# A change to a kernel

A Trainium2 kernel in raw Bass. Each change is traced through the code before it is run; then its result is given, and at the end why.

## The inputs

From the reference program:

~~~python
kernel_name = 'mk_prb_d1_jaxref_r8_6e9a6e'
~~~

The reference program's inputs, by name, type and shape:

~~~text
L0_attn_x: float32 [16, 256, 256]
L0_attn_wq: float32 [256, 256]
L0_attn_wk: float32 [256, 256]
L0_attn_wv: float32 [256, 256]
L0_attn_wo: float32 [256, 256]
L0_attn_fq1_w: float32 [16, 16]
L0_attn_fq1_b: float32 [16]
L0_attn_fq2_w: float32 [16, 16]
L0_attn_fq2_b: float32 [16]
L0_attn_fk1_w: float32 [16, 16]
L0_attn_fk1_b: float32 [16]
L0_attn_fk2_w: float32 [16, 16]
L0_attn_fk2_b: float32 [16]
L0_attn_norm_w: float32 [16]
L0_ffn_router_w: float32 [8, 256]
L0_ffn_gate_w: float32 [8, 512, 256]
L0_ffn_up_w: float32 [8, 512, 256]
L0_ffn_down_w: float32 [8, 256, 512]
~~~

## The kernel

This version passes the check below. Parts that the changes do not touch are left out, as marked.

~~~python
from contextlib import ExitStack
import concourse.bass as bass
from concourse import mybir
from concourse.alu_op_type import AluOpType as ALU
F32 = mybir.dt.float32
F32R = mybir.dt.float32r
BF16 = mybir.dt.bfloat16
I32 = mybir.dt.int32
U32 = mybir.dt.uint32
ACT = mybir.ActivationFunctionType
X_AXIS = mybir.AxisListType.X
P = 128
NT = 4096
D = 256
KC = D // P
BLK = 512
NBLK = NT // BLK
TT = BLK // P
DK = 16
HH = P // DK
PAIRS = HH // 2
NE = 8
NI = 512
IC = NI // P
TOP_P = 0.9
LN_EPS = 1e-5
RMS_EPS = 1e-5
AUG = D + NE
FT = 256
SUB = FT // P
MAX_TILES = NT // FT
WE = KC * NI * 2 + IC * D
PIECES = 4
PW = WE // PIECES
NGROUP = 2 * 2 * PAIRS
NS = 2
LAG = 2
DMA = 16
def group(i):
    return i // (2 * PAIRS), i // PAIRS % 2, i % PAIRS
class Chain:
    def __init__(self, eng, sem, base=None):
        self.eng, self.sem, self.base, self.n = eng, sem, base, 0
    def link(self, ins):
        ins.then_inc(self.sem, 1)
        self.n += 1
        self.eng.wait_ge(self.sem, self.n if self.base is None else self.base + self.n)
class TileCounts:
    def __init__(self, eng, n_tiles):
        self.eng, self.n_tiles = eng, n_tiles
        self.present = eng.alloc_register("tiles_of_expert")
        self.following = eng.alloc_register("tiles_of_next")
        self.load_next(0)
        self.step()
    def load_next(self, e):
        n = self.eng.value_load(self.n_tiles[0:1, bass.ds(e, 1)], min_val=1, max_val=MAX_TILES)
        self.eng.reg_mov(self.following, n)
    def now(self):
        return self.eng.snap(self.present, min_val=1, max_val=MAX_TILES)
    def step(self):
        self.eng.reg_mov(self.present, self.following)
def build(nc, x, wqk_nat, small, wvr, wo, wffn, out):
    ctx = ExitStack()
    with ctx:
        def sb(name, shape, dt=F32):
            return ctx.enter_context(nc.sbuf_tensor(name, shape, dt))
        def ps(name, shape, dt=F32):
            return ctx.enter_context(nc.psum_tensor(name, shape, dt))
        def sem(name):
            return ctx.enter_context(nc.semaphore(name))
        x_blk = x.rearrange("(s t p) d -> s p t d", t=TT, p=P)
        out_blk = out.rearrange("(s t p) d -> s p t d", t=TT, p=P)
        table = nc.dram_tensor("gather_table", [NT, AUG], F32, kind="Internal").ap()
# ... lines 74 to 78 left out
        before = sb("before", [P, P], BF16)
# ... lines 80 to 94 left out
        wo_lo = sb("wo_lo", [P, KC, D], F32R)
        feat = sb("feat", [P, 4, P])
        w_raw = sb("w_raw", [P, WE])
        w_hi = [sb(f"w_hi{i}", [P, WE], F32R) for i in range(2)]
        w_lo = [sb(f"w_lo{i}", [P, WE], F32R) for i in range(2)]
        base = sb("base", [P, TT + 1, NE])
        from_end = sb("from_end", [P, TT])
        tile_no = sb("tile_no", [P, TT])
        idx_acc = sb("idx_acc", [P, NE, 2, NT // P])
        idx_all = sb("idx_all", [P, NE * (NT // P)], U32)
        n_tiles = sb("n_tiles", [1, NE + 1], I32)
        ph1 = ExitStack()
        def sb1(name, shape, dt=F32):
            return ph1.enter_context(nc.sbuf_tensor(name, shape, dt))
        xa = sb1("xa", [P, TT, D])
# ... lines 110 to 124 left out
        kz = sb1("kz", [P, 2, 2, BLK])
        kf = sb1("kf", [P, 2, 2, P])
        k_tok = sb1("k_tok", [P, 2, 2, P])
        kv = sb1("kv", [P, 2, 2, P])
        vz = sb1("vz", [P, TT, 2 * PAIRS, 4, DK])
        s_sb = sb1("s_sb", [P, NS, 4, P])
# ... lines 131 to 155 left out
        ph2 = ctx.enter_context(ExitStack())
        def sb2(name, shape, dt=F32):
            return ph2.enter_context(nc.sbuf_tensor(name, shape, dt))
        idx_f = sb2("idx_f", [P, NE, NT // P])
        cnt_i = sb2("cnt_i", [1, NE], I32)
        xg = sb2("xg", [P, SUB, AUG])
        g_idx = sb2("g_idx", [P, SUB], U32)
        s_idx = sb2("s_idx", [P, SUB], U32)
        gT_hi = sb2("gT_hi", [P, KC, FT], F32R)
        gT_lo = sb2("gT_lo", [P, KC, FT], F32R)
        sg = sb2("sg", [P, IC, FT])
        h = sb2("h", [P, IC, FT])
        h_hi = sb2("h_hi", [P, IC, FT], F32R)
        h_lo = sb2("h_lo", [P, IC, FT], F32R)
        ybuf = sb2("ybuf", [P, SUB, D])
        w_tok = sb2("w_tok", [P, (NE * MAX_TILES + 1) * SUB * NE])
        A = [ps(f"A{i}", [P, 512]) for i in range(4)]
        S = [ps(f"S{i}", [P, 512]) for i in range(2)]
        k_banks = [(A[0], A[2]), (A[3], A[0])]
        q_banks = [(A[1], A[3]), (A[2], A[1])]
# ... lines 176 to 181 left out
        scores_banks = S
        O = [ps(f"O{i}", [P, 512]) for i in range(2)]
# ... lines 184 to 202 left out
        def bank_gu(ic):
            return (A[1], A[2], A[3], S[0])[ic]
# ... lines 205 to 216 left out
            def first_half(s, first, more):
                if not first:
                    sp.wait_ge(y_ok, 2 * s)
                    sp.dma_start(xr[:, :, :], x_blk[s - 1]).then_inc(xr_in, DMA)
                sp.wait_ge(w_ok, s + 1)
                sp.dma_start(table_blk[s], xna[:, :, :]).then_inc(table_in, DMA)
                if not first:
                    sp.wait_ge(y_ok, 2 * s + 2)
                    sp.dma_start(out_blk[s - 1], yout[:, :, :]).then_inc(yout_free, DMA)
                if more:
                    sp.wait_ge(xn_ok, s + 2)
                    sp.dma_start(xa[:, :, :], x_blk[s + 2]).then_inc(x_in, DMA)
            def next_weights(e):
                sp.wait_ge(wsplit, PIECES * e)
                sp.dma_start(w_raw[:, :], wffn[e]).then_inc(w_in, DMA)
# ... lines 232 to 282 left out
            def first_keys(s, half):
                pool.wait_ge(qk_ok, 6 * s + (2, 6)[half])
                first = [kz[:, half, par, :].rearrange("p (b c m) -> p b c m", b=2, c=2)[:, :, 0, :]
                         for par in range(2)]
                g.tensor_tensor(kf[:, half, :, :], first[0], first[1], ALU.add).then_inc(kf_ok, 1)
            def outputs_low(s, half):
                pool.wait_ge(onhi_ok, 2 * s + half + 1)
                g.tensor_tensor(on_lo[:, half, :], on[:, half, :], on_hi[:, half, :].bitcast(F32),
                                ALU.subtract).then_inc(onlo_ok, 1)
            def low_piece(par, c0):
                whi = w_hi[par][:, bass.ds(c0, PW)]
                g.tensor_tensor(w_lo[par][:, bass.ds(c0, PW)], w_raw[:, bass.ds(c0, PW)], whi.bitcast(F32),
                                ALU.subtract).then_inc(wsplit, 1)
            def add_rows():
                for sub in range(SUB):
                    pool.indirect_dma_start(
                        out=out, out_offset=bass.IndirectOffsetOnAxis(ap=s_idx[:, sub:sub + 1], axis=0),
                        in_=ybuf[:, sub, :], in_offset=None, compute_op=ALU.add).then_inc(scattered, DMA)
            def add_zeros(n):
                if n == 0:
                    pool.wait_ge(xn_ok, NBLK)
                    pool.wait_ge(yout_free, 2 * DMA)
                    g.iota(s_idx[:, :], pattern=[[P, SUB]], base=0, channel_multiplier=1).then_inc(pool_step, 1)
                    g.memset(ybuf[:, :, :], 0.0).then_inc(pool_step, 1)
                    pool.wait_ge(pool_step, 13)
                else:
                    pool.wait_ge(scattered, n * (SUB * DMA))
                add_rows()
            def first_half(s, first, last):
                if not first:
                    outputs_low(s - 1, 1)
                first_keys(s, 1)
                if last:
                    for piece in range(PIECES):
                        pool.wait_ge(whi_ok, piece + 1)
                        low_piece(0, piece * PW)
                    add_zeros(0)
            def second_half(s, last):
                if not last:
                    first_keys(s + 1, 0)
                outputs_low(s, 0)
# ... lines 324 to 336 left out
            def link(ins):
                ins.then_inc(pool_step, 1)
                pool.wait_ge(pool_step, pool.snap(step) + 1)
                pool.reg_add(step, step, 1)
                pool.sem_inc(pool_gate, 1)
# ... lines 342 to 350 left out
            def gather(col):
                n = pool.snap(done)
                pool.wait_ge(xg_free, n + 1)
                pool.wait_ge(wt_ok, n + 1)
                pool.sem_inc(pool_gate, 1)
                link(g.tensor_copy(g_idx[:, :], idx_all[:, bass.ds(col, SUB)]))
                for sub in range(SUB):
                    pool.indirect_dma_start(
                        out=xg[:, sub, :], out_offset=None, in_=table,
                        in_offset=bass.IndirectOffsetOnAxis(ap=g_idx[:, sub:sub + 1], axis=0)).then_inc(gathered, DMA)
            def scatter():
                pool.wait_ge(yout_free, DMA * (NBLK + 1))
                n = pool.snap(done)
                pool.wait_ge(ya_ok, n + 1)
                pool.wait_ge(yd_ok, n + 1)
                pool.wait_ge(scattered, (n + 1) * (SUB * DMA))
                pool.sem_inc(pool_gate, 1)
                link(g.tensor_copy(s_idx[:, :], idx_all[:, bass.ds(pool.snap(col2, min_val=0, max_val=NE * (NT // P) - SUB), SUB)]))
                add_rows()
# ... lines 370 to 413 left out
        def _(act):
            a = nc.scalar
            a.preload_act_table_set("natural_log_exp_and_others")
            def token_rstd(s):
                act.wait_ge(var_ok, s + 1)
                a.activation(ln_x[:, :], var_eps[:, :], ACT.Ln).then_inc(ln_x_ok, 1)
                act.wait_ge(ln_x_ok, s + 1)
                a.activation(rstd_x[:, :], ln_x[:, :], ACT.Exp, scale=-0.5).then_inc(rs0_ok, 1)
            def head_rstd(s, half):
                act.wait_ge(ms_ps, 2 * s + half + 1)
                a.activation(ln_o[:, half, :], ms_bank[:, :], ACT.Ln, bias=eps[:, 0:1]).then_inc(ln_o_ok, 1)
                act.wait_ge(ln_o_ok, 2 * s + half + 1)
                a.activation(rstd_o[:, half, :], ln_o[:, half, :], ACT.Exp, scale=-0.5).then_inc(ro_ok, 1)
            def heads_hi(s, half):
                act.wait_ge(on_ok, 2 * s + half + 1)
                a.activation(on_hi[:, half, :], on[:, half, :], ACT.Copy).then_inc(onhi_ok, 1)
            def front(s, banks=xt_banks):
                for c in range(KC):
                    act.wait_ge(xt_ps, KC * s + c + 1)
                    a.activation(xT_hi[:, c, :], banks[c][:, :], ACT.Copy).then_inc(xhi_ok, 1)
            def one_hot_tokens(s):
                act.wait_ge(slot_ok, s + 1)
                a.activation(oh_rhs[:, :, 0, :], oh_hi[:, :, :], ACT.Copy, scale=part[:, 0:1])
                for t in range(TT):
                    e = slice(t * NE, (t + 1) * NE)
                    last = a.activation(oh_rhs[:, e, 1, :], oh_hi[:, e, :], ACT.Copy, scale=tile_no[:, t:t + 1])
                last.then_inc(oh_ok, 1)
            def keys2(s, half):
                act.wait_ge(proj_ps, 4 * s + (1, 4)[half])
                for par in range(2):
                    a.activation(t2k[:, half, par, :], k_banks[half][1][:, :], ACT.Identity, bias=parity_b[:, par:par + 1],
                                 scale=parity[:, par:par + 1]).then_inc(t2_ok, 1)
            def queries2(s, half):
                act.wait_ge(proj_ps, 4 * s + half + 2)
                a.activation(t2q[:, half, :], q_banks[half][1][:, :], ACT.Identity, bias=bq2[:, 0:1],
                             scale=DK ** -0.5).then_inc(t2_ok, 1)
            def high_piece(par, c0):
                a.activation(w_hi[par][:, bass.ds(c0, PW)], w_raw[:, bass.ds(c0, PW)], ACT.Copy).then_inc(whi_ok, 1)
            def values_out(s, t):
                act.wait_ge(v_ps, TT * s + (1, 3, 2, 4)[t])
                a.activation(vz[:, t, :, 0:4:3, :], values_banks[t][:, 0:D].rearrange("p (g e d) -> p g e d", e=2, d=DK),
                             ACT.Copy).then_inc(v_ok, 1)
            def keys_by_token(s, half):
                act.wait_ge(kt_ps, 2 * s + half + 1)
                a.activation(k_tok[:, half, :, :].rearrange("p b m -> p (b m)"), kt_banks[half][:, 0:2 * P],
                             ACT.Copy).then_inc(kt_ok, 1)
            def squares(s, half):
                act.wait_ge(pv_ps, NGROUP * s + NGROUP // 2 * (half + 1))
                a.activation(sq[:, half, :], O[half][:, :], ACT.Square).then_inc(sq_ok, 1)
            def first_half(s, first, last):
                if not first:
                    squares(s - 1, 1)
                values_out(s, 0)
                values_out(s, 2)
                if not first:
                    head_rstd(s - 1, 1)
                    heads_hi(s - 1, 1)
                values_out(s, 1)
                values_out(s, 3)
                keys_by_token(s, 0)
                act.wait_ge(ls_ok, s + 1)
                a.activation(ex[:, :, :], ls[:, :, :], ACT.Exp).then_inc(ex_ok, 1)
                if not last:
                    token_rstd(s + 1)
                if not first:
                    one_hot_tokens(s - 1)
                queries2(s, 1)
                keys2(s, 1)
                if last:
                    act.wait_ge(w_in, DMA)
                    for piece in range(PIECES):
                        high_piece(0, piece * PW)
                keys_by_token(s, 1)
                squares(s, 0)
            def second_half(s, last):
                if not last:
                    front(s + 1)
                head_rstd(s, 0)
                if not last:
                    keys2(s + 1, 0)
                    queries2(s + 1, 0)
                heads_hi(s, 0)
# ... lines 496 to 521 left out
            def tokens_hi(n):
                act.wait_ge(xg_free, n + 2)
                a.activation(gT_hi[:, :, :].rearrange("p c t -> p (c t)"), A[0][:, :], ACT.Copy).then_inc(ghi_ok, 1)
# ... lines 525 to 535 left out
                    def next_weights():
                        act.wait_ge(yd_ok, act.snap(done) + 2)
                        act.wait_ge(w_in, (ep * 2 + (par + 2)) * DMA)
                        act.sem_inc(act_gate, 1)
# ... lines 540 to 567 left out
        def _(dve):
# ... lines 569 to 571 left out
            def norm_stats(s, chain):
                dve.wait_ge(x_in, DMA * s + DMA)
                for t in range(TT):
                    last = v.bn_stats(stats[:, t, :], xa[:, t, :])
                chain.link(last)
                dve.sem_inc(dve_gate, 1)
                for t in range(TT):
                    last = v.bn_aggr(mv[:, t, :], stats[:, t, :])
                chain.link(last)
                v.tensor_scalar(var_eps[:, :], mv[:, :, 1], LN_EPS, None, ALU.add).then_inc(var_ok, 1)
            def norm_refine(s, chain):
                dve.wait_ge(rs0_ok, s + 1)
                chain.link(v.tensor_tensor(newton[:, :], rstd_x[:, :], rstd_x[:, :], ALU.mult))
                chain.link(v.tensor_tensor(newton[:, :], newton[:, :], var_eps[:, :], ALU.mult))
                chain.link(v.tensor_scalar(newton[:, :], newton[:, :], -0.5, 1.5, ALU.mult, ALU.add))
                chain.link(v.tensor_tensor(rstd_x[:, :], rstd_x[:, :], newton[:, :], ALU.mult))
            def norm_apply(s, first=False):
                if not first:
                    dve.wait_ge(table_in, DMA * s)
                    dve.wait_ge(xt_ps, KC * s)
                for t in range(TT):
                    last = v.tensor_scalar(xna[:, t, 0:D], xa[:, t, :], mv[:, t, 0:1], rstd_x[:, t:t + 1],
                                           ALU.subtract, ALU.mult)
                last.then_inc(xn_ok, 1)
            def tokens_low(s, c, banks=xt_banks):
                dve.wait_ge(xhi_ok, KC * s + c + 1)
                v.tensor_tensor(xT_lo[:, c, :], banks[c][:, :], xT_hi[:, c, :].bitcast(F32), ALU.subtract).then_inc(xlo_ok, 1)
            def logits_out(s, half):
                dve.wait_ge(v_ok, TT * s + 2 * half + 2)
                v.tensor_copy(lg[:, half, :], values_banks[half][:, D:AUG])
                v.tensor_copy(lg[:, half + 2, :], values_banks[half + 2][:, D:AUG]).then_inc(lg_ok, 1)
            def queries(s, half):
                dve.wait_ge(t2_ok, 6 * s + half + 3)
                v.scalar_tensor_tensor(q[:, half, :], q_banks[half][0][:, :], smalls[:, 4 * DK:4 * DK + 1], t2q[:, half, :],
                                       ALU.add, ALU.mult).then_inc(qk_ok, 1)
            def keys(s, half):
                for par in range(2):
                    dve.wait_ge(t2_ok, 6 * s + (1, 5)[half] + par)
                    v.scalar_tensor_tensor(kz[:, half, par, :], k_banks[half][0][:, :], smalls[:, 4 * DK + 2:4 * DK + 3],
                                           t2k[:, half, par, :], ALU.add, ALU.mult).then_inc(qk_ok, 1)
            def masked_scores(s, i):
                dve.wait_ge(s_ps, NGROUP * s + i + 1)
                v.tensor_tensor(s_sb[:, i % NS, :, :], scores_banks[i % NS][:, :].rearrange("p (n c) -> p n c", n=4),
                                causal[:, :].unsqueeze(1).to_broadcast([P, 4, P]), ALU.mult).then_inc(s_ok, 1)
            def softmax_head(s, chain):
                dve.wait_ge(lg_ok, 2 * s + 2)
                chain.link(v.tensor_reduce(mx[:, :], lg[:, :, :], axis=X_AXIS, op=ALU.max))
                v.tensor_tensor(ls[:, :, :], lg[:, :, :], mx[:, :].unsqueeze(2).to_broadcast([P, TT, NE]),
                                ALU.subtract).then_inc(ls_ok, 1)
            def softmax_tail(s, chain):
                dve.wait_ge(ex_ok, s + 1)
                chain.link(v.tensor_reduce(sm[:, :], ex[:, :, :], axis=X_AXIS, op=ALU.add))
                chain.link(v.reciprocal(sm[:, :], sm[:, :]))
                chain.link(v.tensor_tensor(pr[:, :, :], ex[:, :, :], sm[:, :].unsqueeze(2).to_broadcast([P, TT, NE]),
                                           ALU.mult))
            def choose(s, step, chain):
                pf = pr[:, :, :].unsqueeze(2).to_broadcast([P, TT, NE, NE])
                pe = pr[:, :, :].unsqueeze(3).to_broadcast([P, TT, NE, NE])
                if step == 0:
                    v.tensor_tensor(c_gt[:, :, :, :], pf, pe, ALU.is_gt)
                    chain.link(v.tensor_tensor(c_eq[:, :, :, :], pf, pe, ALU.is_equal))
                if step == 1:
                    chain.link(v.tensor_tensor(c_eq[:, :, :, :], c_eq[:, :, :, :],
                                               lower_e[:, :, :].unsqueeze(1).to_broadcast([P, TT, NE, NE]), ALU.mult))
                    chain.link(v.tensor_tensor(c_gt[:, :, :, :], c_gt[:, :, :, :], c_eq[:, :, :, :], ALU.add))
                if step == 2:
                    chain.link(v.tensor_tensor(c_gt[:, :, :, :], c_gt[:, :, :, :], pf, ALU.mult))
                    chain.link(v.tensor_reduce(cum[:, :, :], c_gt[:, :, :, :], axis=X_AXIS, op=ALU.add))
                    chain.link(v.tensor_scalar(keep[:, :, :], cum[:, :, :], TOP_P, None, ALU.is_le))
                    v.tensor_copy(sel[:, :, :], keep[:, :, :]).then_inc(sel_ok, 1)
                    v.tensor_tensor(xna[:, :, D:AUG], pr[:, :, :], keep[:, :, :], ALU.mult).then_inc(w_ok, 1)
            def slots(s, step, chain):
                if step == 0:
                    dve.wait_ge(rank_ps, s + 1)
                    for t in range(TT):
                        chain.link(v.tensor_tensor(base[:, t + 1, :], base[:, t, :],
                                                   rank_bank[:, TT * NE + t * NE:TT * NE + (t + 1) * NE], ALU.add))
                    v.tensor_tensor(slot[:, :, :], rank_bank[:, 0:TT * NE].rearrange("p (t e) -> p t e", t=TT),
                                    base[:, 0:TT, :], ALU.add).then_inc(rank_ok, 1)
                    return
                chain.link(v.tensor_scalar(keep[:, :, :], keep[:, :, :], -1.0, 1.0, ALU.mult, ALU.add))
                chain.link(v.tensor_tensor(keep[:, :, :], keep[:, :, :],
                                           from_end[:, :].unsqueeze(2).to_broadcast([P, TT, NE]), ALU.mult))
                dve.wait_ge(rank_ok, s + 1)
                chain.link(v.tensor_tensor(slot[:, :, :], slot[:, :, :], keep[:, :, :], ALU.add))
                chain.link(v.tensor_copy(slot_i[:, :, :], slot[:, :, :]))
                chain.link(v.tensor_scalar(lo_i[:, :, :], slot_i[:, :, :], P - 1, None, ALU.bitwise_and))
                chain.link(v.tensor_copy(slot_lo[:, :, :], lo_i[:, :, :]))
                chain.link(v.tensor_tensor(slot_hi[:, :, :], slot[:, :, :], slot_lo[:, :, :], ALU.subtract))
                n = TT * NE
                hi = slot_hi[:, :, :].rearrange("p t e -> p (t e)")
                v.tensor_tensor(oh_hi[:, :, :], hi_iota[:, :].unsqueeze(1).to_broadcast([P, n, NT // P]),
                                hi.unsqueeze(2).to_broadcast([P, n, NT // P]), ALU.is_equal).then_inc(slot_ok, 1)
                v.tensor_scalar(from_end[:, :], from_end[:, :], float(-BLK), None, ALU.add)
                chain.link(v.tensor_copy(base[:, 0, :], base[:, TT, :]))
            def one_hot(s, t):
                ins = v.tensor_tensor(oh_lo[:, t * NE:(t + 1) * NE, :], lo_iota[:, :].unsqueeze(1).to_broadcast([P, NE, P]),
                                      slot_lo[:, t, :].unsqueeze(2).to_broadcast([P, NE, P]), ALU.is_equal)
                if t == TT - 1:
                    ins.then_inc(lo_ok, 1)
            def head_norm(s, half, chain):
                dve.wait_ge(ro_ok, 2 * s + half + 1)
                v.tensor_tensor(on[:, half, :], O[half][:, :], rstd_o[:, half, :], ALU.mult).then_inc(on_ok, 1)
            def state(s, half):
                dve.wait_ge(kv_ps, 2 * s + half + 1)
                v.tensor_tensor(kv[:, half, :, :], kt_banks[half][:, 2 * P:4 * P].rearrange("p (n m) -> p n m", n=2),
                                head_mask[:, :, :].rearrange("p h d -> p (h d)").unsqueeze(1).to_broadcast([P, 2, P]),
                                ALU.mult).then_inc(kv_ok, 1)
            def add_residual(s, i):
                if i == 0:
                    dve.wait_ge(xr_in, DMA * s + DMA)
                    dve.wait_ge(yout_free, DMA * s + DMA)
                dve.wait_ge(wo_ps, 2 * s + i + 1)
                v.tensor_tensor(yout[:, 2 * i:2 * i + 2, :], wo_banks[i][:, :].rearrange("p (t d) -> p t d", t=2),
                                xr[:, 2 * i:2 * i + 2, :], ALU.add).then_inc(y_ok, 1)
            def add_indices(s):
                dve.wait_ge(idx_ps, s + 1)
                v.tensor_tensor(idx_acc[:, :, :, :].rearrange("p e a n -> p (e a n)"),
                                idx_bank[:, :], idx_acc[:, :, :, :].rearrange("p e a n -> p (e a n)"),
                                ALU.add).then_inc(idx_ok, 1)
                v.tensor_scalar(tile_no[:, :], tile_no[:, :], float(TT), None, ALU.add)
            def first_half(s, first, last, chain):
                logits_out(s, 0)
                masked_scores(s, 0)
                if not first:
                    one_hot(s - 1, 2)
                    one_hot(s - 1, 3)
                    head_norm(s - 1, 1, chain)
                masked_scores(s, 1)
                masked_scores(s, 2)
                if not last:
                    norm_stats(s + 1, chain)
                logits_out(s, 1)
                softmax_head(s, chain)
                softmax_tail(s, chain)
                masked_scores(s, 3)
                if not last:
                    norm_refine(s + 1, chain)
                choose(s, 0, chain)
                masked_scores(s, 4)
                state(s, 0)
                queries(s, 1)
                choose(s, 1, chain)
                masked_scores(s, 5)
                choose(s, 2, chain)
                masked_scores(s, 6)
                keys(s, 1)
                masked_scores(s, 7)
                if not first:
                    add_residual(s - 1, 0)
                if not last:
                    norm_apply(s + 1)
                masked_scores(s, 8)
                slots(s, 0, chain)
                masked_scores(s, 9)
                if not first:
                    add_residual(s - 1, 1)
                masked_scores(s, 10)
                if not first:
                    add_indices(s - 1)
            def second_half(s, last, chain):
                masked_scores(s, 11)
                state(s, 1)
                masked_scores(s, 12)
                if not last:
                    for c in range(KC):
                        tokens_low(s + 1, c)
                masked_scores(s, 13)
                if not last:
                    slots(s, 1, chain)
                    one_hot(s, 0)
                masked_scores(s, 14)
                head_norm(s, 0, chain)
                if not last:
                    keys(s + 1, 0)
                masked_scores(s, 15)
                if last:
                    slots(s, 1, chain)
                    one_hot(s, 0)
                    head_norm(s, 1, chain)
                one_hot(s, 1)
                if not last:
                    queries(s + 1, 0)
# ... lines 755 to 786 left out
            v.tensor_tensor(wo_lo[:, :, :], wo_raw, wo_hi[:, :, :].bitcast(F32), ALU.subtract).then_inc(split_ok, 1)
            v.memset(mx[:, :], 0.0).then_inc(y_ok, 2)
            v.memset(sm[:, :], 0.0).then_inc(idx_ok, 1)
            dve.wait_ge(counts, 1)
            keys(0, 0)
# ... lines 792 to 825 left out
            def tokens_lo(n):
                dve.wait_ge(ghi_ok, n + 1)
                v.tensor_tensor(gT_lo[:, :, :].rearrange("p c t -> p (c t)"), A[0][:, :],
                                gT_hi[:, :, :].rearrange("p c t -> p (c t)").bitcast(F32), ALU.subtract).then_inc(glo_ok, 1)
                v.tensor_copy(w_tok[:, bass.ds(n * (SUB * NE), SUB * NE)].rearrange("p (a e) -> p a e", a=SUB),
                              xg[:, :, D:AUG]).then_inc(wt_ok, 1)
            tokens_lo(0)
            tiles = TileCounts(dve, n_tiles)
            with dve.Fori(0, NE // 2) as ep:
                for par in range(2):
                    n = tiles.now()
                    tiles.load_next(ep * 2 + (par + 1))
                    with dve.Fori(0, n):
# ... lines 839 to 845 left out
                        tokens_lo(t + 1)
                        dve.wait_ge(y_ps, t * SUB + 2)
                        dve.wait_ge(scattered, (t + 3) * (SUB * DMA))
                        v.tensor_scalar(ybuf[:, 1, :], O[1][:, 0:D],
                                        w_tok[:, bass.ds(t * (SUB * NE) + (NE + par) + ep * 2, 1)], None,
# ... lines 851 to 854 left out
        def _(pe):
            mm = nc.tensor.matmul
            def product(out_ap, l_hi, l_lo, r_hi, r_lo, n, k):
                mm(out_ap, l_hi, r_hi, start=(k == 0), stop=False)
                mm(out_ap, l_hi, r_lo, start=False, stop=False)
                return mm(out_ap, l_lo, r_hi, start=False, stop=(k == n - 1))
            def transposes(s, c, banks=xt_banks):
                pe.wait_ge(xn_ok, s + 1)
                for t in range(TT):
                    last = nc.tensor.transpose(banks[c][:, t * P:(t + 1) * P], xna[:, t, c * P:(c + 1) * P], ident[:, :])
                last.then_inc(xt_ps, 1)
            def project(bank, f, half):
                w = slice(half * P, (half + 1) * P)
                for c in range(KC):
                    last = product(bank[:, :], wqk_hi[:, f, c, w], wqk_lo[:, f, c, w], xT_hi[:, c, :], xT_lo[:, c, :], KC, c)
                return last
            def values_logits(s, t):
                tok = slice(t * P, (t + 1) * P)
                for c in range(KC):
                    o = product(values_banks[t][:, 0:AUG], xT_hi[:, c, tok], xT_lo[:, c, tok],
                                wvr_hi[:, c, :], wvr_lo[:, c, :], KC, c)
                o.then_inc(v_ps, 1)
            def scores(s, i):
                half, chunk, g = group(i)
                if i == NGROUP // 2:
                    pe.wait_ge(qk_ok, 6 * s + 6)
                rows = slice(32 * g, 32 * g + 32)
                for n in range(4):
                    t, par = n // 2 * 2 + chunk, n % 2
                    tok = slice(t * P, (t + 1) * P)
                    last = mm(scores_banks[i % NS][:, n * P:(n + 1) * P], kz[rows, half, par, tok], q[rows, half, tok],
                              start=True, stop=True, tile_position=(32 * g, 0))
                last.then_inc(s_ps, 1)
            def values(s, i, first=False):
                half, chunk, g = group(i)
                if i % (NGROUP // 2) == 0 and not first:
                    pe.wait_ge(on_ok, 2 * s - 1 + half)
                if i == 0:
                    pe.wait_ge(v_ok, TT * s + 2)
                if i == PAIRS:
                    pe.wait_ge(v_ok, TT * s + TT)
                if chunk == 1 and g == 0:
                    pe.wait_ge(kv_ok, 2 * s + half + 1)
                    for b in range(2):
                        second = slice((2 * b + 1) * P, (2 * b + 2) * P)
                        mm(O[half][:, second], kv[:, half, b, :], q[:, half, second], start=False, stop=True,
                           skip_group_check=True)
                pe.wait_ge(s_ok, NGROUP * s + i + 1)
                for n in range(4):
                    t, par = n // 2 * 2 + chunk, n % 2
                    w = vz[:, t, half * PAIRS + g, 2 * par:2 * par + 2, :].rearrange("p a d -> p (a d)")
                    last = mm(O[half][32 * g:32 * g + 32, t * P:(t + 1) * P], w, s_sb[:, i % NS, n, :],
                              start=(chunk == 0 and n == 0), stop=True, skip_group_check=True, tile_position=(0, 32 * g))
                last.then_inc(pv_ps, 1)
            def mean_squares(s, half):
                pe.wait_ge(sq_ok, 2 * s + half + 1)
                mm(ms_bank[:, :], head_mean[:, :], sq[:, half, :], start=True, stop=True).then_inc(ms_ps, 1)
            def slot_tokens(s):
                pe.wait_ge(oh_ok, s + 1)
                pe.wait_ge(lo_ok, s + 1)
                for e in range(NE):
                    for t in range(TT):
                        n = t * NE + e
                        o = mm(idx_bank[:, e * 64:(e + 1) * 64], oh_lo[:, n, :],
                               oh_rhs[:, n, :, :].rearrange("p a n -> p (a n)"), start=(t == 0), stop=(t == TT - 1))
                o.then_inc(idx_ps, 1)
            def output_projection(s, i):
                pe.wait_ge(onlo_ok, 2 * s + 2)
                for t in (2 * i, 2 * i + 1):
                    tok = slice(t * P, (t + 1) * P)
                    for half in range(2):
                        o = product(wo_banks[i][:, t % 2 * D:(t % 2 + 1) * D], on_hi[:, half, tok], on_lo[:, half, tok],
                                    wo_hi[:, half, :], wo_lo[:, half, :], 2, half)
                o.then_inc(wo_ps, 1)
            def keys_by_token(s, half):
                pe.wait_ge(kf_ok, 2 * s + half + 1)
                for b in range(2):
                    o = nc.tensor.transpose(kt_banks[half][:, b * P:(b + 1) * P], kf[:, half, b, :], ident[:, :])
                o.then_inc(kt_ps, 1)
            def state(s, half):
                pe.wait_ge(kt_ok, 2 * s + half + 1)
                for b in range(2):
                    rhs = vz[:, 2 * b, half * PAIRS:(half + 1) * PAIRS, 0:4:3, :]
                    o = mm(kt_banks[half][:, (2 + b) * P:(3 + b) * P], k_tok[:, half, b, :], rhs, start=True, stop=True)
                o.then_inc(kv_ps, 1)
            def ranks(s):
                pe.wait_ge(sel_ok, s + 1)
                chosen = sel[:, :, :].rearrange("p t e -> p (t e)")
                mm(rank_bank[:, 0:TT * NE], before[:, :], chosen, start=True, stop=True)
                mm(rank_bank[:, TT * NE:2 * TT * NE], ones_bf[:, :], chosen, start=True, stop=True).then_inc(rank_ps, 1)
            def first_half(s, first):
                pe.wait_ge(qk_ok, 6 * s + 2)
                if first:
                    pe.wait_ge(split_ok, 2)
                values_logits(s, 0)
                values_logits(s, 2)
                pe.wait_ge(qk_ok, 6 * s + 3)
                scores(s, 0)
                scores(s, 1)
                if not first:
                    mean_squares(s - 1, 1)
                for i in range(NGROUP // 2 + 1):
                    values(s, i, first)
                    scores(s, i + NS)
                    if i == 0:
                        if not first:
                            pe.wait_ge(ln_o_ok, 2 * s)
                        values_logits(s, 1)
                        values_logits(s, 3)
                        pe.wait_ge(lg_ok, 2 * s + 1)
                        keys_by_token(s, 0)
                    if i == 1:
                        project(q_banks[1][0], 0, 1)
                    if i == 2:
                        pe.wait_ge(lg_ok, 2 * s + 2)
                        project(q_banks[1][1], 1, 1).then_inc(proj_ps, 1)
                        state(s, 0)
                    if i == 3:
                        project(k_banks[1][0], 2, 1)
                    if i == 4:
                        project(k_banks[1][1], 3, 1).then_inc(proj_ps, 1)
                    if i == 5 and not first:
                        pe.wait_ge(qk_ok, 6 * s + 4)
                        output_projection(s - 1, 0)
                    if i == 7:
                        if not first:
                            output_projection(s - 1, 1)
                        keys_by_token(s, 1)
                        ranks(s)
                    if i == 8:
                        state(s, 1)
                        pe.wait_ge(rank_ok, s + 1)
                        if not first:
                            slot_tokens(s - 1)
            def second_half(s, last):
                for i in range(NGROUP // 2 + 1, NGROUP):
                    values(s, i)
                    if i + NS < NGROUP:
                        scores(s, i + NS)
                    if i == 9 and not last:
                        pe.wait_ge(y_ok, 2 * s + 1)
                        transposes(s + 1, 0)
                    if i == 10:
                        if not last:
                            pe.wait_ge(idx_ok, s + 1)
                            transposes(s + 1, 1)
                        pe.wait_ge(y_ok, 2 * s + 2)
                        mean_squares(s, 0)
                    if last:
                        continue
                    if i == 11:
                        pe.wait_ge(xlo_ok, KC * s + 2 * KC)
                        project(k_banks[0][0], 2, 0)
                    if i == 12:
                        project(k_banks[0][1], 3, 0).then_inc(proj_ps, 1)
                    if i == 13:
                        pe.wait_ge(ln_o_ok, 2 * s + 1)
                        project(q_banks[0][0], 0, 0)
                    if i == 14:
                        project(q_banks[0][1], 1, 0).then_inc(proj_ps, 1)
            pe.wait_ge(natural, DMA)
            for f in range(4):
                pe.wait_ge(feat_ok, f + 1)
# ... lines 1018 to 1027 left out
            pe.wait_ge(fused_ok, 4)
            pe.wait_ge(xlo_ok, KC)
            for banks, f in ((k_banks[0], 2), (q_banks[0], 0)):
                project(banks[0], f, 0)
                project(banks[1], f + 1, 0).then_inc(proj_ps, 1)
            first_half(0, True)
            with pe.Fori(0, NBLK - 2) as s:
# ... lines 1035 to 1038 left out
            second_half(NBLK - 1, True)
            pe.wait_ge(ln_o_ok, 2 * NBLK - 1)
            mean_squares(NBLK - 1, 1)
            output_projection(NBLK - 1, 0)
            pe.wait_ge(idx_ok, NBLK)
            slot_tokens(NBLK - 1)
            pe.wait_ge(ln_o_ok, 2 * NBLK)
            output_projection(NBLK - 1, 1)
            pe.nop().then_inc(xg_free, 1)
# ... lines 1048 to 1050 left out
            def tokens(n):
                pe.wait_ge(gathered, n * (SUB * DMA) + SUB * DMA)
                for c in range(KC):
                    for sub in range(SUB):
                        last = nc.tensor.transpose(A[0][:, c * FT + sub * P:c * FT + (sub + 1) * P],
                                                   xg[:, sub, c * P:(c + 1) * P], ident[:, :])
                last.then_inc(xg_free, 1)
            tokens(0)
            pe.wait_ge(y_ok, 2 * NBLK + 2)
            tiles = TileCounts(pe, n_tiles)
            with pe.Fori(0, NE // 2) as ep:
# ... lines 1062 to 1091 left out
def kernel(**inputs):
# ... lines 1093 to 1097 left out
    heads = lambda v: np.tile(v, (HH, 1))
# ... lines 1099 to 1111 left out
    args = {n: nc.dram_tensor(n, v.shape, mybir.dt.from_np(v.dtype), kind="ExternalInput").ap()
            for n, v in arrays.items()}
    out = nc.dram_tensor("out", [NT, D], F32, kind="ExternalOutput").ap()
# ... lines 1115 to 1118 left out
~~~

## The check

Each version is built for the chip and then run in the instruction-level simulator with its race detector on. The run must end, and the outputs must be finite and agree with the reference within bounds. A version can fail by a data race, a semaphore race, a deadlock, NaN or inf, wrong values, a read of memory that it has not written, or a refusal by the build. The simulator fills memory that was never written with NaN and refuses most reads of bytes that still belong to an earlier tile.

## Change 1, to the kernel above

~~~diff
--- before.py
+++ after.py
@@ -33,11 +33,12 @@
 PIECES = 4
 PW = WE // PIECES
 NGROUP = 2 * 2 * PAIRS
-NS = 2
+NS = 8
 LAG = 2
 DMA = 16
-def group(i):
-    return i // (2 * PAIRS), i // PAIRS % 2, i % PAIRS
+def pair(p):
+    g = p % 2 * 2
+    return p // 4, p // 2 % 2, (g, g + 1)
 class Chain:
     def __init__(self, eng, sem, base=None):
         self.eng, self.sem, self.base, self.n = eng, sem, base, 0
@@ -95,14 +96,16 @@
         wo_lo = sb("wo_lo", [P, KC, D], F32R)
         feat = sb("feat", [P, 4, P])
         w_raw = sb("w_raw", [P, WE])
-        w_hi = [sb(f"w_hi{i}", [P, WE], F32R) for i in range(2)]
-        w_lo = [sb(f"w_lo{i}", [P, WE], F32R) for i in range(2)]
+        w_hi = [sb("w_hi0", [P, WE], F32R)]
+        w_lo = [sb("w_lo0", [P, WE], F32R)]
         base = sb("base", [P, TT + 1, NE])
         from_end = sb("from_end", [P, TT])
         tile_no = sb("tile_no", [P, TT])
         idx_acc = sb("idx_acc", [P, NE, 2, NT // P])
         idx_all = sb("idx_all", [P, NE * (NT // P)], U32)
         n_tiles = sb("n_tiles", [1, NE + 1], I32)
+        ybuf = sb("ybuf", [P, SUB, D])
+        s_idx = sb("s_idx", [P, SUB], U32)
         ph1 = ExitStack()
         def sb1(name, shape, dt=F32):
             return ph1.enter_context(nc.sbuf_tensor(name, shape, dt))
@@ -156,18 +159,18 @@
         ph2 = ctx.enter_context(ExitStack())
         def sb2(name, shape, dt=F32):
             return ph2.enter_context(nc.sbuf_tensor(name, shape, dt))
+        w_hi.append(sb2("w_hi1", [P, WE], F32R))
+        w_lo.append(sb2("w_lo1", [P, WE], F32R))
         idx_f = sb2("idx_f", [P, NE, NT // P])
         cnt_i = sb2("cnt_i", [1, NE], I32)
         xg = sb2("xg", [P, SUB, AUG])
         g_idx = sb2("g_idx", [P, SUB], U32)
-        s_idx = sb2("s_idx", [P, SUB], U32)
         gT_hi = sb2("gT_hi", [P, KC, FT], F32R)
         gT_lo = sb2("gT_lo", [P, KC, FT], F32R)
         sg = sb2("sg", [P, IC, FT])
         h = sb2("h", [P, IC, FT])
         h_hi = sb2("h_hi", [P, IC, FT], F32R)
         h_lo = sb2("h_lo", [P, IC, FT], F32R)
-        ybuf = sb2("ybuf", [P, SUB, D])
         w_tok = sb2("w_tok", [P, (NE * MAX_TILES + 1) * SUB * NE])
         A = [ps(f"A{i}", [P, 512]) for i in range(4)]
         S = [ps(f"S{i}", [P, 512]) for i in range(2)]
@@ -458,7 +461,7 @@
                 a.activation(k_tok[:, half, :, :].rearrange("p b m -> p (b m)"), kt_banks[half][:, 0:2 * P],
                              ACT.Copy).then_inc(kt_ok, 1)
             def squares(s, half):
-                act.wait_ge(pv_ps, NGROUP * s + NGROUP // 2 * (half + 1))
+                act.wait_ge(pv_ps, 4 * s + 2 * (half + 1))
                 a.activation(sq[:, half, :], O[half][:, :], ACT.Square).then_inc(sq_ok, 1)
             def first_half(s, first, last):
                 if not first:
@@ -611,7 +614,7 @@
                                            t2k[:, half, par, :], ALU.add, ALU.mult).then_inc(qk_ok, 1)
             def masked_scores(s, i):
                 dve.wait_ge(s_ps, NGROUP * s + i + 1)
-                v.tensor_tensor(s_sb[:, i % NS, :, :], scores_banks[i % NS][:, :].rearrange("p (n c) -> p n c", n=4),
+                v.tensor_tensor(s_sb[:, i % NS, :, :], scores_banks[i % 2][:, :].rearrange("p (n c) -> p n c", n=4),
                                 causal[:, :].unsqueeze(1).to_broadcast([P, 4, P]), ALU.mult).then_inc(s_ok, 1)
             def softmax_head(s, chain):
                 dve.wait_ge(lg_ok, 2 * s + 2)
@@ -693,58 +696,57 @@
             def first_half(s, first, last, chain):
                 logits_out(s, 0)
                 masked_scores(s, 0)
+                masked_scores(s, 1)
                 if not first:
                     one_hot(s - 1, 2)
                     one_hot(s - 1, 3)
                     head_norm(s - 1, 1, chain)
-                masked_scores(s, 1)
+                logits_out(s, 1)
                 masked_scores(s, 2)
+                masked_scores(s, 3)
+                softmax_head(s, chain)
                 if not last:
                     norm_stats(s + 1, chain)
-                logits_out(s, 1)
-                softmax_head(s, chain)
                 softmax_tail(s, chain)
-                masked_scores(s, 3)
+                masked_scores(s, 4)
+                masked_scores(s, 5)
+                state(s, 0)
+                queries(s, 1)
                 if not last:
                     norm_refine(s + 1, chain)
                 choose(s, 0, chain)
-                masked_scores(s, 4)
-                state(s, 0)
-                queries(s, 1)
+                masked_scores(s, 6)
+                masked_scores(s, 7)
+                keys(s, 1)
                 choose(s, 1, chain)
-                masked_scores(s, 5)
                 choose(s, 2, chain)
-                masked_scores(s, 6)
-                keys(s, 1)
-                masked_scores(s, 7)
+                masked_scores(s, 8)
+                masked_scores(s, 9)
                 if not first:
                     add_residual(s - 1, 0)
+                    add_residual(s - 1, 1)
+                slots(s, 0, chain)
                 if not last:
                     norm_apply(s + 1)
-                masked_scores(s, 8)
-                slots(s, 0, chain)
-                masked_scores(s, 9)
-                if not first:
-                    add_residual(s - 1, 1)
                 masked_scores(s, 10)
+                masked_scores(s, 11)
+                state(s, 1)
                 if not first:
                     add_indices(s - 1)
             def second_half(s, last, chain):
-                masked_scores(s, 11)
-                state(s, 1)
+                if not last:
+                    slots(s, 1, chain)
                 masked_scores(s, 12)
+                masked_scores(s, 13)
                 if not last:
                     for c in range(KC):
                         tokens_low(s + 1, c)
-                masked_scores(s, 13)
-                if not last:
-                    slots(s, 1, chain)
                     one_hot(s, 0)
                 masked_scores(s, 14)
+                masked_scores(s, 15)
                 head_norm(s, 0, chain)
                 if not last:
                     keys(s + 1, 0)
-                masked_scores(s, 15)
                 if last:
                     slots(s, 1, chain)
                     one_hot(s, 0)
@@ -874,37 +876,42 @@
                     o = product(values_banks[t][:, 0:AUG], xT_hi[:, c, tok], xT_lo[:, c, tok],
                                 wvr_hi[:, c, :], wvr_lo[:, c, :], KC, c)
                 o.then_inc(v_ps, 1)
-            def scores(s, i):
-                half, chunk, g = group(i)
-                if i == NGROUP // 2:
+            def scores(s, p, first=False):
+                half, chunk, gs = pair(p)
+                if p == 4:
                     pe.wait_ge(qk_ok, 6 * s + 6)
-                rows = slice(32 * g, 32 * g + 32)
+                if p or not first:
+                    pe.wait_ge(s_ok, NGROUP * s + 2 * p)
                 for n in range(4):
                     t, par = n // 2 * 2 + chunk, n % 2
                     tok = slice(t * P, (t + 1) * P)
-                    last = mm(scores_banks[i % NS][:, n * P:(n + 1) * P], kz[rows, half, par, tok], q[rows, half, tok],
-                              start=True, stop=True, tile_position=(32 * g, 0))
-                last.then_inc(s_ps, 1)
-            def values(s, i, first=False):
-                half, chunk, g = group(i)
-                if i % (NGROUP // 2) == 0 and not first:
+                    for b, g in enumerate(gs):
+                        rows = slice(32 * g, 32 * g + 32)
+                        last = mm(scores_banks[b][:, n * P:(n + 1) * P], kz[rows, half, par, tok], q[rows, half, tok],
+                                  start=True, stop=True, tile_position=(32 * g, 0))
+                        if n == 3:
+                            last.then_inc(s_ps, 1)
+            def values(s, k, first=False):
+                half, chunk = k // 2, k % 2
+                if chunk == 0 and not first:
                     pe.wait_ge(on_ok, 2 * s - 1 + half)
-                if i == 0:
+                if k == 0:
                     pe.wait_ge(v_ok, TT * s + 2)
-                if i == PAIRS:
+                if k == 1:
                     pe.wait_ge(v_ok, TT * s + TT)
-                if chunk == 1 and g == 0:
+                if chunk == 1:
                     pe.wait_ge(kv_ok, 2 * s + half + 1)
                     for b in range(2):
                         second = slice((2 * b + 1) * P, (2 * b + 2) * P)
                         mm(O[half][:, second], kv[:, half, b, :], q[:, half, second], start=False, stop=True,
                            skip_group_check=True)
-                pe.wait_ge(s_ok, NGROUP * s + i + 1)
+                pe.wait_ge(s_ok, NGROUP * s + PAIRS * (k + 1))
                 for n in range(4):
                     t, par = n // 2 * 2 + chunk, n % 2
-                    w = vz[:, t, half * PAIRS + g, 2 * par:2 * par + 2, :].rearrange("p a d -> p (a d)")
-                    last = mm(O[half][32 * g:32 * g + 32, t * P:(t + 1) * P], w, s_sb[:, i % NS, n, :],
-                              start=(chunk == 0 and n == 0), stop=True, skip_group_check=True, tile_position=(0, 32 * g))
+                    for g in range(PAIRS):
+                        w = vz[:, t, half * PAIRS + g, 2 * par:2 * par + 2, :].rearrange("p a d -> p (a d)")
+                        last = mm(O[half][32 * g:32 * g + 32, t * P:(t + 1) * P], w, s_sb[:, (PAIRS * k + g) % NS, n, :],
+                                  start=(chunk == 0 and n == 0), stop=True, skip_group_check=True, tile_position=(0, 32 * g))
                 last.then_inc(pv_ps, 1)
             def mean_squares(s, half):
                 pe.wait_ge(sq_ok, 2 * s + half + 1)
@@ -949,69 +956,59 @@
                 values_logits(s, 0)
                 values_logits(s, 2)
                 pe.wait_ge(qk_ok, 6 * s + 3)
-                scores(s, 0)
+                scores(s, 0, first)
+                if not first:
+                    mean_squares(s - 1, 1)
+                    pe.wait_ge(ln_o_ok, 2 * s)
+                values_logits(s, 1)
+                values_logits(s, 3)
+                pe.wait_ge(lg_ok, 2 * s + 1)
+                keys_by_token(s, 0)
                 scores(s, 1)
-                if not first:
-                    mean_squares(s - 1, 1)
-                for i in range(NGROUP // 2 + 1):
-                    values(s, i, first)
-                    scores(s, i + NS)
-                    if i == 0:
-                        if not first:
-                            pe.wait_ge(ln_o_ok, 2 * s)
-                        values_logits(s, 1)
-                        values_logits(s, 3)
-                        pe.wait_ge(lg_ok, 2 * s + 1)
-                        keys_by_token(s, 0)
-                    if i == 1:
-                        project(q_banks[1][0], 0, 1)
-                    if i == 2:
-                        pe.wait_ge(lg_ok, 2 * s + 2)
-                        project(q_banks[1][1], 1, 1).then_inc(proj_ps, 1)
-                        state(s, 0)
-                    if i == 3:
-                        project(k_banks[1][0], 2, 1)
-                    if i == 4:
-                        project(k_banks[1][1], 3, 1).then_inc(proj_ps, 1)
-                    if i == 5 and not first:
-                        pe.wait_ge(qk_ok, 6 * s + 4)
-                        output_projection(s - 1, 0)
-                    if i == 7:
-                        if not first:
-                            output_projection(s - 1, 1)
-                        keys_by_token(s, 1)
-                        ranks(s)
-                    if i == 8:
-                        state(s, 1)
-                        pe.wait_ge(rank_ok, s + 1)
-                        if not first:
-                            slot_tokens(s - 1)
-            def second_half(s, last):
-                for i in range(NGROUP // 2 + 1, NGROUP):
-                    values(s, i)
-                    if i + NS < NGROUP:
-                        scores(s, i + NS)
-                    if i == 9 and not last:
-                        pe.wait_ge(y_ok, 2 * s + 1)
-                        transposes(s + 1, 0)
-                    if i == 10:
-                        if not last:
-                            pe.wait_ge(idx_ok, s + 1)
-                            transposes(s + 1, 1)
-                        pe.wait_ge(y_ok, 2 * s + 2)
-                        mean_squares(s, 0)
-                    if last:
-                        continue
-                    if i == 11:
-                        pe.wait_ge(xlo_ok, KC * s + 2 * KC)
-                        project(k_banks[0][0], 2, 0)
-                    if i == 12:
-                        project(k_banks[0][1], 3, 0).then_inc(proj_ps, 1)
-                    if i == 13:
-                        pe.wait_ge(ln_o_ok, 2 * s + 1)
-                        project(q_banks[0][0], 0, 0)
-                    if i == 14:
-                        project(q_banks[0][1], 1, 0).then_inc(proj_ps, 1)
+                project(q_banks[1][0], 0, 1)
+                pe.wait_ge(lg_ok, 2 * s + 2)
+                project(q_banks[1][1], 1, 1).then_inc(proj_ps, 1)
+                state(s, 0)
+                scores(s, 2)
+                values(s, 0, first)
+                project(k_banks[1][0], 2, 1)
+                pe.wait_ge(kv_ok, 2 * s + 1)
+                project(k_banks[1][1], 3, 1).then_inc(proj_ps, 1)
+                scores(s, 3)
+                if not first:
+                    pe.wait_ge(qk_ok, 6 * s + 4)
+                    output_projection(s - 1, 0)
+                    output_projection(s - 1, 1)
+                scores(s, 4)
+                values(s, 1)
+                keys_by_token(s, 1)
+                ranks(s)
+                scores(s, 5)
+                state(s, 1)
+                pe.wait_ge(rank_ok, s + 1)
+                if not first:
+                    slot_tokens(s - 1)
+            def second_half(s, last, first=False):
+                if not last:
+                    pe.wait_ge(y_ok, 2 * s + 1)
+                    transposes(s + 1, 0)
+                scores(s, 6)
+                values(s, 2, first)
+                if not last:
+                    pe.wait_ge(idx_ok, s + 1)
+                    transposes(s + 1, 1)
+                pe.wait_ge(y_ok, 2 * s + 2)
+                mean_squares(s, 0)
+                scores(s, 7)
+                if not last:
+                    pe.wait_ge(xlo_ok, KC * s + 2 * KC)
+                    project(k_banks[0][0], 2, 0)
+                    project(k_banks[0][1], 3, 0).then_inc(proj_ps, 1)
+                    pe.wait_ge(ln_o_ok, 2 * s + 1)
+                    project(q_banks[0][0], 0, 0)
+                    pe.wait_ge(kv_ok, 2 * s + 2)
+                    project(q_banks[0][1], 1, 0).then_inc(proj_ps, 1)
+                values(s, 3)
             pe.wait_ge(natural, DMA)
             for f in range(4):
                 pe.wait_ge(feat_ok, f + 1)
~~~

### Trace

1. Diff, in order.
- `NS` becomes 8. `group(i)` becomes `pair(p)`, two row groups per call.
- `w_hi[1]`, `w_lo[1]` move to phase-2 space. `ybuf`, `s_idx` move to common space.
- `squares` waits on `pv_ps` at 4 per block.
- `masked_scores` reads `scores_banks[i % 2]` and writes `s_sb[i % 8]`.
- DVE `first_half` and `second_half` are reordered.
- PE `scores` gains an `s_ok` wait and alternates S0/S1. `values(k)` covers four groups and increments `pv_ps` once.
- PE halves are flattened, with new `kv_ok` waits.

2. Index map. HH=8, PAIRS=4, NGROUP=16. p=0 gives half 0, chunk 0, g 0,1; p=1 gives g 2,3; p=2 gives chunk 1; p=4 gives half 1; p=7 gives half 1, chunk 1, g 2,3. So pair p is groups 2p, 2p+1. `values(k)` reads slots `(4k+g) % 8`: k=0 slots 0-3, k=1 slots 4-7, k=2 slots 0-3, k=3 slots 4-7. Half and chunk agree on both sides.

3. Can DVE overwrite an `s_sb` slot before PE reads it? The mask waits only on `s_ps`. Groups 8 to 11 come from `scores` 4 and 5, issued after `values(0)`. Groups 12 to 15 come from `scores` 6 and 7, after `values(1)`. The next block's groups 0 to 3 follow `values(2)`, and its groups 4 to 7 follow `values(3)`. The Trainium skill states that matmuls complete in program order, so `s_ps` proves the reads are over.

4. S banks. `scores(s,p)` waits `s_ok >= 16s+2p`, so masks through 2p-1 are finished: p=1 at s=0 waits 2; p=7 at s=3 waits 62. The first call skips the wait on fresh banks, fresh in that no mask has read them yet. Each bank's n==3 matmul increments `s_ps`; mask 2p reads S0 while S1 may still be written, a different bank. Could two row tiles meet in one bank? Inside a call, g even writes S0 and g odd writes S1; between calls `s_ok` separates them. The row-tile hazard in the skill's PSUM page is avoided.

5. O accumulation. With chunk 0, n=0, each g starts its own 32-partition quadrant of `O[half]`. Later columns overwrite on clear bits, par 1 adds. In chunk 1 the `kv` product overwrites t=1,3, then the groups add. No second start clears an open sum. `values` uses full rows and differs only in column tiles, which may share a bank.

6. Counts. `pv_ps` rises by 4 per block; `squares` half 0 waits 4s+2 and half 1 waits 4s+4, matching `values(1)` and `values(3)`. `values(0,2)` now gets `first=False` and waits `on_ok >= 2*0-1+1 = 0`, which is met. For s=5 it waits 10, head_norm(4,1). The last line of the count closes.

7. A banks. `k_banks[1][1]` is A0; formerly `values(4)` supplied `kv_ok` 2s+1 before that projection. Its replacement is `pe.wait_ge(kv_ok, 2 * s + 1)`. `q_banks[0][1]` is A3; formerly `values(12)` supplied 2s+2, now also explicit. `q_banks[1][0]` follows `lg_ok` 2s+1, `q_banks[1][1]` follows 2s+2, and `logits_out` itself waited for ACT's `v_ok`. Output projections keep `qk_ok` 6s+4; both residual reads gate `y_ok` 2s+1 and 2s+2. `keys_by_token(s,1)` and `ranks` follow `scores(4)` with `qk_ok` 6s+6. The bank assignments for kt, wo, ms, rank, idx and xt are left out; the waits that accompanied them are retained.

8. Deadlock, middle block. DVE takes logits 0, masks 0,1 from `scores(0)`, then head_norm(s-1,1), needing ACT's rstd. PE issues `mean_squares(s-1,1)` right after `scores(0)`, so it proceeds. ACT heads_hi then values 1,3 feed logits 1. Masks 2,3 come from `scores(1)`; PE's transposes of keys precede it and need `lg_ok` 2s+1 only. `softmax_tail` needs ACT Exp, which needs `kt_ps` and `ls_ok`, both earlier. `norm_stats` precedes `softmax_tail`, and ACT's `token_rstd` precedes `queries2`, so DVE `queries(s,1)` is fed. `state(s,0)` on DVE follows masks 4,5, and PE reaches the `kv_ok` wait after `scores(2)`. No cycle.

9. Continued. `ranks` needs `sel_ok`, from `choose` step 2 before mask 8; `slots(s,0)` gets `rank_ps`. `norm_apply(s+1)` needs `table_in`, which SP issues after `w_ok`, before its next `y_ok` wait. `state(s,1)` on DVE follows mask 11 and is fed after `scores(5)`. In `second_half`, masks 12,13 use `scores(6)`; PE's transposes precede `scores(7)`, so `tokens_low` before mask 14 is safe. Last block: masks 14,15, then head_norm(7,0) fed by `mean_squares(7,0)`; `pv_ps` 32 arrives from `values(7,3)`.

10. Data reuse after reordering. `slots(s,1)` now opens `second_half`, after `add_indices(s-1)`, so `oh_lo`, `oh_rhs` and `tile_no` are past `slot_tokens(s-1)`. It waits `rank_ok` for `slot`. ACT's earlier `oh_hi` read precedes `queries2(s,1)`, which DVE waited for. `q[:,1]` is read by `values(s,3)`, before the next block's projection that releases `queries(s+1,1)`. `kv[:,1]` is rewritten only after `state(s+1,1)`. The chain links per block keep their number.

11. Space and aliasing. WE=3072, so each moved weight is 12 KiB. Common space falls 24 KiB and gains about 2 KiB; `s_sb` adds 12 KiB, so phase 1 falls about 10 KiB and phase 2 is level. Does moving phase-2 offsets hit live phase-1 bytes? `ybuf` and `s_idx`, written by `add_zeros(0)` while block 7 runs, are now in common space, so that write is safe. `w_hi[1]` is written after `w_in` reaches 32 and a `yd_ok` wait. `idx_f`, `cnt_i` and `xg` shift 24 KiB up over other phase-1 tensors. The phase-1 layout and the tail of DVE are left out, so overlap with, for example, `yout` under its final store cannot be confirmed or excluded. It remains a residual race risk.

12. Weighing. No certain fault appears: counts, slots, banks and queue orders close, and the two implicit `kv_ok` protections were replaced. The riskiest printed access is the A0 projection into `k_banks[1][1]`, closed by `kv_ok` 2s+1. The unprinted risk is phase-2 aliasing, a race if anything. The forecast is a pass.

Verdict before the run: it passes the check (chance of passing: 72 in 100).

### Result

The version passed the check.

## Why change 1 passed

A near version failed with a data race:

~~~text
RaceCondition: Single-core race (core 0)
WRITE(ybuf) without proper synchronization with prior op READ(kv) which is PE instruction #2085, but this WRITE is only synchronized with PE instructions through #2052.
Prior Instruction I-3138 :  PE Matmult wait:S[kv_ok]>=15 out=[dt.float32@O0_set+128:[[512, 128], [1, 128]]] in=[dt.float32@q_set+128:[[1024, 128], [1, 128]], dt.float32@kv_set:[[512, 128], [1, 128]]] start_tensor_calc=False stop_tensor_calc=True tile_size=(128, 128) tile_position=(0, 0) 
Current Instruction I-214 :  PL Memset out=[dt.float32@ybuf_set:[[512, 128], [1, 512]]] mode=Const constant=0  update:S[pool_step]++1
~~~

From that version to this one:

~~~diff
--- before.py
+++ after.py
@@ -105,4 +105,6 @@
         idx_all = sb("idx_all", [P, NE * (NT // P)], U32)
         n_tiles = sb("n_tiles", [1, NE + 1], I32)
+        ybuf = sb("ybuf", [P, SUB, D])
+        s_idx = sb("s_idx", [P, SUB], U32)
         ph1 = ExitStack()
         def sb1(name, shape, dt=F32):
@@ -164,5 +166,4 @@
         xg = sb2("xg", [P, SUB, AUG])
         g_idx = sb2("g_idx", [P, SUB], U32)
-        s_idx = sb2("s_idx", [P, SUB], U32)
         gT_hi = sb2("gT_hi", [P, KC, FT], F32R)
         gT_lo = sb2("gT_lo", [P, KC, FT], F32R)
@@ -171,5 +172,4 @@
         h_hi = sb2("h_hi", [P, IC, FT], F32R)
         h_lo = sb2("h_lo", [P, IC, FT], F32R)
-        ybuf = sb2("ybuf", [P, SUB, D])
         w_tok = sb2("w_tok", [P, (NE * MAX_TILES + 1) * SUB * NE])
         A = [ps(f"A{i}", [P, 512]) for i in range(4)]
~~~

The weakest point is the Pool work that starts early. In the last block `add_zeros(0)` writes `s_idx` and clears `ybuf` after waiting on `xn_ok` at `NBLK` and `yout_free` at `2 * DMA`. The `whi_ok` waits before it concern weights. None of these waits, nor the `qk_ok` wait of `first_keys(7, 1)` ahead of them, reaches `values(7, 1)`.

In the near version `ybuf` was still made with `sb2`, in space that overlays phase-1 tensors. The message names the memset of `ybuf` against a PE read of `kv` with `kv_ok>=15`. Since `2 * s + half + 1` is 15 for s=7, half=0, that read is the `kv` product in `values(7, 1)`. The write was ordered only through PE #2052, and the read is #2085.

This version declares `ybuf = sb("ybuf", [P, SUB, D])` and `s_idx = sb("s_idx", [P, SUB], U32)` before `ph1` opens, so neither shares bytes with a phase-1 tensor. The deciding rule comes from the code and the message: a buffer written before phase 1 ends must not lie over phase-1 memory still being read.

The original kernel also had `ybuf` in `sb2`. Likely its different layout put `ybuf` over bytes whose readers the waits already covered, but the full layout is left out.

The new `s_ok` and `kv_ok` waits guard the reordered PSUM reuse; removing them was not run.

On a chip. No chip run of this version is shown, and a pass in the simulator leaves that open.

The trace in hindsight. The forecast was right. Step 11 reached the deciding place: `ybuf` and `s_idx` are written during block 7 and "are now in common space". Step 12 then ranked the A0 projection as the riskiest printed access and left phase-2 aliasing as the unprinted risk, while the near run shows that the overlay decided.

Step 8 is false in "need `lg_ok` 2s+1 only": `keys_by_token(s, 0)` also waits `kf_ok` at 2s+1, which Pool's `first_keys` supplies.

Step 4's "fresh banks" for the skipped first wait rests on left-out lines. So does step 11's doubt about other phase-2 tensors over phase-1 bytes. The result settles both for the simulator's race detector only.

To carry over. When tensors move between a common area and an overlaid phase area, list each phase-2 buffer written before phase 1 ends, and check that it sits outside the overlay or that its waits cover the last reader of the bytes beneath it.
